# A change to a kernel

A Trainium2 kernel in raw Bass. Each change is traced through the code before it is run; then its result is given, and at the end why.

## The inputs

From the reference program:

~~~python
kernel_name = 'mk_flamingo_gated_d1_seqx_r8_055a3b'
~~~

The reference program's inputs, by name, type and shape:

~~~text
x: float32 [4, 256, 256]
ctx_2048: float32 [4, 256, 256]
g_xattn: float32 [1]
g_ffn: float32 [1]
L0_xattn_ln_w: float32 [256]
L0_xattn_ln_b: float32 [256]
L0_xattn_wq: float32 [2048, 256]
L0_xattn_wq_scale: float32 []
L0_xattn_q_in_scale: float32 [256]
L0_xattn_wqx: float32 [2048, 256]
L0_xattn_wqx_scale: float32 []
L0_xattn_qx_in_scale: float32 [256]
L0_xattn_wk: float32 [1024, 256]
L0_xattn_wk_scale: float32 []
L0_xattn_k_in_scale: float32 [256]
L0_xattn_wv: float32 [1024, 256]
L0_xattn_wv_scale: float32 []
L0_xattn_v_in_scale: float32 [256]
L0_xattn_w_kv_x: float32 [2048, 256]
L0_xattn_qln_w: float32 [128]
L0_xattn_qln_b: float32 [128]
L0_xattn_kln_w: float32 [128]
L0_xattn_kln_b: float32 [128]
L0_xattn_qxln_w: float32 [128]
L0_xattn_qxln_b: float32 [128]
L0_xattn_kxln_w: float32 [128]
L0_xattn_kxln_b: float32 [128]
L0_xattn_wproj: float32 [256, 4096]
L0_xattn_proj_w_scale: float32 []
L0_xattn_proj_in_scale: float32 []
L0_xattn_proj_smooth: float32 [4096]
L0_ffn_w_gate: float32 [256, 8]
L0_ffn_w1: float32 [8, 256, 512]
L0_ffn_w3: float32 [8, 256, 512]
L0_ffn_w2: float32 [8, 512, 256]
~~~

## The kernel

This version passes the check below. Parts that the changes do not touch are left out, as marked.

~~~python
from contextlib import ExitStack
import concourse.bass as bass
from concourse import mybir
P = 128
F32, F32R = mybir.dt.float32, mybir.dt.float32r
BF16, F16, I16 = mybir.dt.bfloat16, mybir.dt.float16, mybir.dt.int16
ALU = mybir.AluOpType
ACT = mybir.ActivationFunctionType
AX = mybir.AxisListType.X
EPS = 1e-5
FP8_MAX = 448.0
GRID = 2.0 ** -8
# ... lines 13 to 18 left out
def attention(nc, x, ctxT, wT, wkvT, wpT, cols, eye, acc, attn_gate, ident, col, half, spare, row_norm):
    B, S, H = x.shape
    T = B * S
    NT = T // P
    KT = H // P
    ST = S // P
    D = P
    G = 8
    BLK = 8 * D
    NC_C = 6
    HC = 2 * S
    es = ExitStack()
    with es:
        def sb(name, shape, dt=F32):
            return es.enter_context(nc.sbuf_tensor(name, shape, dt))
        def sem(name):
            return es.enter_context(nc.semaphore(name))
        def bank(name):
            return es.enter_context(nc.psum_tensor(name, [P, 512], F32))
        inv_in = sb("inv_in", [P, 8])
        inv_smooth = sb("inv_smooth", [P, 32])
        head_w = sb("head_w", [P, 8])
# ... lines 41 to 46 stand in the diff
        start = sb("start", [P, QN + NC_C * D // 2])
        xq = sb("xq", [P, 4, KT, T], F32R)
        ctx_hi = sb("ctx_hi", [P, KT, T], F32R)
        ctx_lo = sb("ctx_lo", [P, KT, T], F32R)
        w_raw = spare[:].rearrange("p (k c) -> p k c", k=KT)
# ... lines 52 to 56 left out
        w_scale = sb("w_scale", [P, KT, 8])
        w_mean = sb("w_mean", [P, KT, NC_C])
# ... lines 59 to 78 left out
        y_bf = sb("y_bf", [P, 2, 2 * S], BF16)
        y16 = sb("y16", [P, 2, 2 * S], F16)
        cq = sb("cq", [P, 2, 2, 2 * S], F32R)
        gate = sb("gate", [P, 4])
        pj_a, pj_b = bank("pj_a"), bank("pj_b")
        s_bank = [bank("s_0"), bank("s_1")]
        t_bank = [bank("t_0"), bank("t_1")]
        o_bank, acc_bank = bank("o_bank"), bank("acc_bank")
        cols_loaded = sem("cols_loaded")
        x_loaded = [sem(f"x_loaded_{c}") for c in range(3)]
        ctx_loaded = [sem(f"ctx_loaded_{c}") for c in range(3)]
        w_loaded, wp_loaded = sem("w_loaded"), sem("wp_loaded")
# ... lines 91 to 97 stand in the diff
        wp_hi_done, wp_ready = sem("wp_hi_done"), sem("wp_ready")
        pj_done, stats_ready, var_eps, rstd_ready, normq_done, normkv_done = (
            sem("pj_done"), sem("stats_ready"), sem("var_eps"), sem("rstd_ready"),
            sem("normq_done"), sem("normkv_done"))
        tq_done, aff_done, qhi_done, khi_done, ksplit_done, qsplit_done, xsplit_done = (
            sem("tq_done"), sem("aff_done"), sem("qhi_done"), sem("khi_done"), sem("ksplit_done"),
            sem("qsplit_done"), sem("xsplit_done"))
        scores_done, max_done, exp_done, rsum_ready, probs_ready = (
            sem("scores_done"), sem("max_done"), sem("exp_done"), sem("rsum_ready"), sem("probs_ready"))
        pt_done, pthi_done, ptlo_done = sem("pt_done"), sem("pthi_done"), sem("ptlo_done")
        pv_done, o_read, clip_done, grid_done, cq_done = (
            sem("pv_done"), sem("o_read"), sem("clip_done"), sem("grid_done"), sem("cq_done"))
        out_done, acc_read = sem("out_done"), sem("acc_read")
        gated, x_reloaded, x1_ready = sem("gated"), sem("x_reloaded"), sem("x1_ready")
        x1_stats, x1_mean, x1_eps, x1_rstd_ready = sem("x1_stats"), sem("x1_mean"), sem("x1_eps"), sem("x1_rstd_ready")
        act_gate, w_meaned, w_scales_ready = sem("act_gate"), sem("w_meaned"), sem("w_scales_ready")
        ones_set, inverted = sem("ones_set"), sem("inverted")
        pool_gate, sync_gate, var_eps0 = sem("pool_gate"), sem("sync_gate"), sem("var_eps0")
        W_DMAS = 6
        U = B * G
# ... lines 118 to 135 stand in the diff
            return not isinstance(unit, int) or unit < U
        def later(g, par, b, by):
# ... lines 138 to 147 stand in the diff
            wkv_v = wkvT.rearrange("(k p) c -> p k c", p=P)
            wp_v = wpT.rearrange("(n p) o -> p n o", p=P)
            def load_w(g):
                for blk, src, at, n in ((0, wq_v, g * 2 * D, 2), (2, wq_v, g * 2 * D + 2 * G * D, 2),
                                        (4, wq_v, g * D + 4 * G * D, 1), (7, wq_v, g * D + 5 * G * D, 1),
                                        (5, wkv_v, g * D, 1), (6, wkv_v, g * D + G * D, 1)):
                    sp.dma_start(w_raw[:, :, blk * D:(blk + n) * D],
                                 src[:, :, bass.ds(at, n * D)]).then_inc(w_loaded, 16)
            def load_wp(g):
                for a in range(2):
                    sp.dma_start(wp_raw[:, 2 * a:2 * a + 2, :],
                                 wp_v[:, bass.ds(g * 2 + a * 2 * G, 2), :]).then_inc(wp_loaded, 16)
            def load_x(c):
                t = slice(*chunks[c])
                sp.dma_start(acc[:, t], x.rearrange("b (s p) h -> p (b s) h", p=P)[:, t]).then_inc(x_loaded[c], 16)
# ... lines 163 to 182 left out
            sp.wait_ge(w_ready, G)
            sp.dma_start(x1, x.rearrange("b (s p) h -> p (b s) h", p=P)).then_inc(x_reloaded, 16)
        @block.tensor
        def _(pe):
            def project_q(v, par, b, st, to=pj_a, free=None):
                n = 2 * v + st if free is None else free
                t0 = (b * ST + st) * P
                if above(n, 0):
                    pe.wait_ge(normq_done, n)
# ... lines 192 to 196 left out
            def project_kv(v, par, b, st, to=pj_b, free=None):
                n = 2 * v + st if free is None else free
                t0 = (b * ST + st) * P
                if above(n, 0):
                    pe.wait_ge(normkv_done, n)
# ... lines 202 to 210 left out
            def scores(u, b, a, st):
# ... lines 212 to 226 left out
            def turn_probs(u, a, st):
# ... lines 228 to 236 left out
            def turn_heads(u, b, i, to=hd_bank):
                if i < 2:
                    pe.wait_ge((normq_done, normkv_done)[i], 2 * u + 2)
                if u > 0:
                    pe.wait_ge(aff_done, 3 * u + i)
# ... lines 242 to 246 left out
            def values(u, b, a):
# ... lines 248 to 274 left out
            def turn_input(c):
                pe.wait_ge(z_ready, c + 1)
                if c == 2:
                    pe.wait_ge(xq_y, 16)
                for k in range(KT):
                    for j, t in enumerate(range(*chunks[c])):
                        to = t_bank[c][:, (k * 2 + j) * P:(k * 2 + j + 1) * P] if c < 2 else t_bank[k][:, j * P:(j + 1) * P]
                        m = pe.transpose(to, acc[:, t, k * P:(k + 1) * P], ident[:])
                m.then_inc(zt_done, 1)
            pe.wait_ge(cols_loaded, 32)
            turn_input(0)
            turn_input(1)
            pe.wait_ge(xq_ready, 8)
            pe.wait_ge(w_ready, 1)
            for n in range(2):
                project_q(0, 0, 0, n, early_banks[n][0], 0)
# ... lines 291 to 307 stand in the diff
                bh = later(g, par, b, 1)[2]
                g1, p1, b1 = later(g, par, b, -1)
                g2, p2, b2 = later(g, par, b, -2)
                if above(u, 0):
                    turn_probs(u - 1, 1, 0)
                scores(u, b, 0, 0)
# ... lines 314 to 322 stand in the diff
                    project_q(u + 2, pv, bv, 0)
                if above(u, 0):
                    turn_probs(u - 1, 1, 1)
                if below(u + 2):
                    project_kv(u + 2, pv, bv, 0)
# ... lines 328 to 337 left out
                if below(u + 2):
                    project_q(u + 2, pv, bv, 1)
                    project_kv(u + 2, pv, bv, 1)
                values(u, b, 0)
                if above(u, 0):
# ... lines 343 to 349 stand in the diff
            values(U - 1, B - 1, 1)
            for st in range(ST):
                out_project(G - 1, 1, B - 1, U - 1, st)
        @block.scalar
        def _(act):
            def square_q(v, st, src=pj_a):
                act.wait_ge(pj_done, 2 * (2 * v + st) + 1)
                for j in range(4):
                    act.activation(sq_junk[:, j, :], src[:, j * D:(j + 1) * D], ACT.Square, scale=float(D) ** -0.5,
                                   accum_out=ssq[:, st, j:j + 1])
            def square_kv(v, b, st, src=pj_b):
                act.wait_ge(pj_done, 2 * (2 * v + st) + 2)
                for j in range(2):
                    act.activation(sq_junk[:, 4 + j, :], src[:, j * D:(j + 1) * D], ACT.Square, scale=float(D) ** -0.5,
                                   accum_out=ssq[:, st, 4 + j:5 + j])
                if st == 0 and above(v, B - 1):
                    act.wait_ge(pv_done, 2 * v - 2 * B + 2)
                act.copy(v_hi[:, b, st, :], src[:, 2 * D:4 * D]).then_inc(stats_ready, 1)
            def exps(u, a, st):
                f = 4 * u + 2 * a + st
                act.wait_ge(max_done, f + 1)
                if above(f, 1):
                    act.wait_ge(pt_done, f - 1)
                for h in range(2):
                    e = act.activation(probs[:, st, h * S:(h + 1) * S], s_bank[st][:, h * S:(h + 1) * S], ACT.Exp,
                                       bias=nmax[:, st, h:h + 1], accum_out=psumm[:, st, h:h + 1])
                e.then_inc(exp_done, 1)
            def probs_hi(u, a, st):
                act.wait_ge(pt_done, 4 * u + 2 * a + st + 1)
                act.copy(pt_hi[:, :, st * P:(st + 1) * P],
                         pt_bank[:].rearrange("p (n s) -> p n s", n=4)).then_inc(pthi_done, 1)
            def affine(u, i, src=hd_bank):
                act.wait_ge(tq_done, 3 * u + i + 1)
                at = (0, 2 * HC, HC)[i]
                for w, c0, n in (((0, 0, HC),), ((2, 0, S), (3, S, S)), ((1, 0, HC),))[i]:
                    m = act.activation(qk[:, at + c0:at + c0 + n], src[:, c0:c0 + n], ACT.Identity,
                                       scale=head_w[:, 2 * w:2 * w + 1], bias=head_w[:, 2 * w + 1:2 * w + 2])
                m.then_inc(aff_done, 1)
            def smooth(g, u, a):
# ... lines 389 to 393 left out
                    act.wait_ge(clip_done, n - 1)
                    if not isinstance(n, int):
                        act.sem_inc(act_gate, 1)
                for h in range(2):
                    m = act.activation(y_bf[:, a, h * S:(h + 1) * S], o_bank[:, h * S:(h + 1) * S], ACT.Copy,
# ... lines 399 to 408 stand in the diff
                act.copy(w_ring[:, par, 0, k, c0:c0 + BLK // 2], w_raw[:, k, c0:c0 + BLK // 2]).then_inc(w_hi_done, 1)
            act.wait_ge(cols_loaded, 32)
            act.activation(gate[:, 0:1], col[:, C_SCAL + S_GX:C_SCAL + S_GX + 1], ACT.Tanh).then_inc(gated, 1)
# ... lines 412 to 419 stand in the diff
                act.wait_ge(ctx_loaded[c], 16)
                t = slice(chunks[c][0] * P, chunks[c][1] * P)
                act.copy(ctx_hi[:, :, t], ctx_raw[:, :, t]).then_inc(ctx_hi_done, 1)
            def square(n):
                v, st = n // ST, n % ST
                if n >= 1:
                    act.wait_ge(stats_ready, n)
                if n >= 2:
                    act.wait_ge(rstd_ready, n - 1)
                square_q(v, st, early_banks[n][0])
                square_kv(v, v, st, early_banks[n][1])
# ... lines 431 to 460 stand in the diff
                    for n in ((c,) if g > 0 else (c, c + 1)):
                        if 0 <= n < 4:
                            weights_hi(g + 1, (g + 1) % 2, n)
            def step(g, par, b):
# ... lines 465 to 483 stand in the diff
                probs_hi(u, 0, 0)
                if below(u + 1):
                    affine(u + 1, 1)
                probs_hi(u, 0, 1)
                exps(u, 1, 0)
                if below(u + 2):
                    square_q(u + 2, 1)
# ... lines 491 to 497 stand in the diff
        @block.vector
        def _(dve):
            def head_bc(r, n):
                return r.rearrange("p (n o) -> p n o", o=1).broadcast_to([P, n, D])
            def normalise_q(v, b, st, src=pj_a):
                dve.wait_ge(rstd_ready, 2 * v + st + 1)
                dve.tensor_tensor(qn[:, b % 2, st, 0:4 * D].rearrange("p (n d) -> p n d", d=D),
                                  src[:].rearrange("p (n d) -> p n d", d=D), head_bc(rstd[:, st, 0:4], 4),
                                  ALU.mult).then_inc(normq_done, 1)
            def normalise_kv(v, b, st, src=pj_b):
                dve.wait_ge(rstd_ready, 2 * v + st + 1)
                dve.tensor_tensor(qn[:, b % 2, st, 4 * D:6 * D].rearrange("p (n d) -> p n d", d=D),
                                  src[:, 0:2 * D].rearrange("p (n d) -> p n d", d=D),
                                  head_bc(rstd[:, st, 4:6], 2), ALU.mult)
                dve.tensor_tensor(v_lo[:, b, st, :], src[:, 2 * D:4 * D], v_hi[:, b, st, :].bitcast(F32),
                                  ALU.subtract).then_inc(normkv_done, 1)
            def split_heads(u, b, i):
                c = slice(*((0, HC), (2 * HC, 3 * HC), (HC, 2 * HC))[i])
                if i == 1:
                    dve.wait_ge(aff_done, 3 * u + 2)
# ... lines 518 to 523 left out
            def row_max(u, a, st):
                dve.wait_ge(scores_done, 4 * u + 2 * a + st + 1)
                dve.tensor_reduce(nmax[:, st, :], s_bank[st][:].rearrange("p (h t) -> p h t", h=2), AX, ALU.max,
                                  negate=True).then_inc(max_done, 1)
            def row_sum(u, a, st):
                dve.wait_ge(exp_done, 4 * u + 2 * a + st + 1)
                dve.reciprocal(rsum[:, st, :], psumm[:, st, :]).then_inc(rsum_ready, 1)
            def probs_lo(u, a, st):
                dve.wait_ge(pthi_done, 4 * u + 2 * a + st + 1)
                c = slice(st * P, (st + 1) * P)
                dve.tensor_tensor(pt_lo[:, :, c], pt_bank[:].rearrange("p (n s) -> p n s", n=4),
                                  pt_hi[:, :, c].bitcast(F32), ALU.subtract).then_inc(ptlo_done, 1)
            def quantise(u, a):
# ... lines 537 to 540 left out
                dve.tensor_scalar(y16[:, a, :], y_bf[:, a, :], -CLIP, CLIP, ALU.max, ALU.min).then_inc(clip_done, 1)
                dve.wait_ge(clip_done, n + 1)
                dve.tensor_scalar(y16[:, a, :].bitcast(I16), y16[:, a, :].bitcast(I16), ROUND7, -ROUND7,
                                  ALU.add, ALU.add).then_inc(grid_done, 1)
            def accumulate(u, b):
                dve.wait_ge(out_done, u + 1)
                a = acc[:, b * ST:(b + 1) * ST, :].rearrange("p s h -> p (s h)")
                if u < B:
                    dve.tensor_copy(a, acc_bank[:]).then_inc(acc_read, 1)
                else:
                    dve.tensor_tensor(a, acc_bank[:], a, ALU.add).then_inc(acc_read, 1)
            def x1_tiles(b):
# ... lines 553 to 555 left out
                dve.wait_ge(acc_read, U - B + b + 1)
                for t in tiles:
                    dve.scalar_tensor_tensor(x1[:, t, :], acc[:, t, :], attn_gate[:, 0:1], x1[:, t, :],
                                             ALU.mult, ALU.add).then_inc(x1_ready, 1)
# ... lines 560 to 565 left out
            def x1_normalise(b):
                dve.wait_ge(x1_rstd_ready, b + 1)
                for t in range(b * ST, (b + 1) * ST):
                    dve.tensor_scalar(acc[:, t, :], x1[:, t, :], x1_mv[:, t, 0:1], x1_rstd[:, t:t + 1],
                                      ALU.subtract, ALU.mult).then_inc(row_norm, 1)
            def sum_weights(g, k):
                dve.wait_ge(w_loaded, 16 * W_DMAS * (g + 1))
                dve.tensor_reduce(w_sum[:, k], w_raw[:, k, 0:NC_C * D].rearrange("p (n d) -> p n d", d=D), AX,
                                  ALU.add).then_inc(w_summed, 1)
                dve.wait_ge(w_summed, KT * g + (1 - k if g == 0 else k) + 1)
                dve.tensor_scalar(w_mean[:, k], w_sum[:, k], -1.0 / D, None, ALU.mult).then_inc(w_meaned, 1)
            def centre_weights(g, k, blocks):
                dve.wait_ge(w_meaned, KT * g + (1 - k if g == 0 else k) + 1)
                for n in blocks:
                    w = w_raw[:, k, n * D:(n + 1) * D]
                    if n < NC_C:
                        m = dve.tensor_scalar(w, w, w_mean[:, k, n:n + 1], w_scale[:, k, n:n + 1], ALU.add, ALU.mult)
                    else:
                        m = dve.tensor_scalar(w, w, w_scale[:, k, n:n + 1], None, ALU.mult)
# ... lines 585 to 595 stand in the diff
                dve.wait_ge(x_loaded[c], 16)
                for t in tiles:
                    dve.bn_stats(stat6[:, t, :], acc[:, t, :]).then_inc(ln_chain, 1)
                dve.wait_ge(ln_chain, tiles[-1] + 1)
                for t in tiles:
                    m = dve.bn_aggr(mv[:, t, :], stat6[:, t, :])
                m.then_inc(ln_stats, 1)
            def row_normalise(c):
                dve.wait_ge(ln_rstd, c + 1)
                for t in range(*chunks[c]):
                    m = dve.tensor_scalar(acc[:, t, :], acc[:, t, :], mv[:, t, 0:1], lnr[:, t:t + 1], ALU.subtract, ALU.mult)
                m.then_inc(z_ready, 1)
# ... lines 608 to 615 stand in the diff
                dve.wait_ge(xq_clip, n + 1)
                dve.tensor_scalar(to, to, ROUND7, -ROUND7, ALU.add, ALU.add).then_inc(xq_grid, 1)
            def quantise_in(first, last):
                for n in range(first, last):
                    clip_in(n)
                    if n > first:
                        round_in(n - 1)
                round_in(last - 1)
            def ctx_rest(c):
                dve.wait_ge(ctx_hi_done, c + 1)
                t = slice(chunks[c][0] * P, chunks[c][1] * P)
                dve.tensor_tensor(ctx_lo[:, :, t], ctx_raw[:, :, t], ctx_hi[:, :, t].bitcast(F32),
                                  ALU.subtract).then_inc(ctx_split, 1)
            dve.memset(half[:], -0.5).then_inc(ones_set, 1)
            dve.memset(w_scale[:], 1.0).then_inc(ones_set, 1)
# ... lines 631 to 638 left out
            dve.tensor_scalar(inv_smooth[:], inv_smooth[:], GRID, None, ALU.mult)
            for i in range(4):
                v = inv_in[:, i * KT:(i + 1) * KT]
                dve.scalar_tensor_tensor(in_scale[:, i * KT:(i + 1) * KT], v, GRID, col[:, C_LNW:C_LNW + KT], ALU.mult, ALU.mult)
                m = dve.scalar_tensor_tensor(in_shift[:, i * KT:(i + 1) * KT], v, GRID, col[:, C_LNB:C_LNB + KT],
# ... lines 644 to 697 stand in the diff
                    centre_weights(g + 2, 0, ((0, 1, 2, 3), (4, 5, 7))[place])
                if b == 0 and g > 0 and g + 1 < G:
                    centre_weights(g + 1, 1, ((0, 1, 2, 3), (4, 5, 7))[place])
# ... lines 701 to 725 stand in the diff
                    for c in ((0, 1) if g == 0 else (2,)):
# ... lines 727 to 733 stand in the diff
                probs_lo(u, 0, 0)
                if below(u + 2):
                    normalise_kv(u + 2, bv, 0)
                row_max(u, 1, 0)
                row_max(u, 1, 1)
# ... lines 739 to 750 left out
                if g + 1 < G and g > 0 and b == 0:
                    for c in (0, 1):
                        weights_lo(g + 1, 1 - par, c)
                if g + 1 < G and b == 1:
# ... lines 755 to 761 stand in the diff
            probs_lo(U - 1, 1, 1)
            x1_tiles(B - 2)
            quantise(U - 1, 1)
            x1_normalise(B - 3)
# ... lines 766 to 770 left out
        def _(pool):
# ... lines 772 to 775 left out
            def power(v, st):
                n = 2 * v + st
                wait(stats_ready, n + 1)
                pool.tensor_scalar(rstd[:, st, 0:6], ssq[:, st, 0:6], EPS, 1.0, ALU.add, ALU.mult).then_inc(var_eps, 1)
                wait(var_eps, n + 1)
                pool.tensor_tensor(rstd[:, st, 0:6], rstd[:, st, 0:6], half[:, 0:6], ALU.pow).then_inc(rstd_ready, 1)
            def scale_probs(u, a, st):
                wait(rsum_ready, 4 * u + 2 * a + st + 1)
                for h in range(2):
                    c = slice(h * S, (h + 1) * S)
                    m = pool.tensor_scalar(probs[:, st, c], probs[:, st, c], rsum[:, st, h:h + 1], 1.0,
                                           ALU.mult, ALU.mult)
                m.then_inc(probs_ready, 1)
            def heads_hi(u, b, i):
                wait(aff_done, 3 * u + i + 1)
                c = slice(i // 2 * HC, (i // 2 + 1) * HC)
                pool.tensor_scalar(qk_hi[:, b % 2, c], qk[:, c], 1.0, 1.0, ALU.mult, ALU.mult).then_inc(qhi_done, 1)
# ... lines 793 to 798 left out
            def x1_power(b):
                pool.wait_ge(x1_mean, (b + 1) * ST)
                r = x1_rstd[:, b * ST:(b + 1) * ST]
                pool.tensor_scalar(r, x1_mv[:, b * ST:(b + 1) * ST, 1], EPS, 1.0, ALU.add, ALU.mult).then_inc(x1_eps, 1)
                pool.wait_ge(x1_eps, b + 1)
                pool.tensor_tensor(r, r, half[:, 0:ST], ALU.pow).then_inc(x1_rstd_ready, 1)
            def wp_hi(g, par, a):
                if a == 0:
                    wait(wp_loaded, 32 * (g + 1))
                    if above(g, 1):
                        wait(out_done, 4 * (g - 1))
                n = slice(2 * a, 2 * a + 2)
                pool.tensor_scalar(wp_ring[:, par, 0, n], wp_raw[:, n], 1.0, 1.0, ALU.mult, ALU.mult).then_inc(wp_hi_done, 1)
            def wp_lo(g, par, a):
                wait(wp_hi_done, 2 * g + a + 1)
                n = slice(2 * a, 2 * a + 2)
                m = pool.tensor_tensor(wp_ring[:, par, 1, n], wp_raw[:, n], wp_ring[:, par, 0, n].bitcast(F32),
                                       ALU.subtract)
                if a == 1:
                    m.then_inc(wp_ready, 1)
            def row_power(c):
                t = slice(*chunks[c])
                pool.wait_ge(ln_stats, c + 1)
# ... lines 822 to 827 stand in the diff
                pool.tensor_scalar(to, y, 1.0 / GRID, 1.0, ALU.mult, ALU.mult).then_inc(xq_ready, 1)
# ... lines 829 to 870 stand in the diff
                if isinstance(u, int) and u == U - 1:
# ... lines 872 to 892 stand in the diff
            x1_power(B - 2)
            widen(U - 1, B - 1, 1)
            x1_power(B - 1)
def experts(nc, w_gate, w1, w3, w2, tables, out, acc, attn_gate, ident, col, half, spare, row_norm, x_hat, row_sum, SLOTS):
    NT, H = acc.shape[1:]
    E, _, I = w1.shape
    KT, IT = H // P, I // P
    TOP = 2
    CAP = 30.0
    es = ExitStack()
    with es:
        def sb(name, shape, dt=F32):
            return es.enter_context(nc.sbuf_tensor(name, shape, dt))
        def sem(name):
            return es.enter_context(nc.semaphore(name))
# ... lines 908 to 926 left out
        before = sb("before", [P, P], BF16)
# ... lines 928 to 961 left out
        gw_loaded, e_loaded = sem("gw_loaded"), sem("e_loaded")
        xnt_turned, xnt_ready = sem("xnt_turned"), sem("xnt_ready")
        logits_done, capped, routed, exped = sem("logits_done"), sem("capped"), sem("routed"), sem("exped")
# ... lines 965 to 976 left out
        def steps(eng, step):
            for n in range(3):
                step(n, n % 2)
            with eng.Fori(0, (SLOTS - 7) // 2) as pair:
                step(2 * pair + 3, 1)
                step(2 * pair + 4, 0)
            for n in range(SLOTS - 4, SLOTS):
                step(n, n % 2)
# ... lines 985 to 1012 left out
        def _(pe):
# ... lines 1014 to 1091 left out
            def step(n, par):
# ... lines 1093 to 1105 left out
        def _(act):
# ... lines 1107 to 1114 left out
            act.activation(cap[:], y_bank[0][:, 0:NT * E].rearrange("p (t e) -> p t e", e=E), ACT.Tanh,
                           scale=1.0 / CAP).then_inc(capped, 1)
# ... lines 1117 to 1125 left out
            def step(n, par):
# ... lines 1127 to 1138 left out
        def _(dve):
# ... lines 1140 to 1222 left out
            def step(n, par):
                dve.wait_ge(silu_done, n + 1)
                dve.wait_ge(h_done, 2 * n + 2)
                if least(n, 2):
                    dve.wait_ge(ht_done, n - 1)
                dve.tensor_tensor(hid[:, par, :], h3_bank[par][:], act_h[:, par, :], ALU.mult).then_inc(hid_ready, 1)
                if least(n, 1):
                    take_y(n - 1, 1 - par)
# ... lines 1231 to 1258 left out
def block_kernel(nc, x, ctxT, wT, wkvT, wpT, cols, eye, w_gate, w1, w3, w2, tables, out):
    B, S, H = x.shape
    slots = slot_count(B * S, w1.shape[0])
    x_hat = nc.dram_tensor("x_hat", [B * S + P, H], F32).ap()
    row_sum = nc.dram_tensor("row_sum", [B * S + P, H], F32).ap()
    with (
        nc.sbuf_tensor("acc", [P, B * S // P, H], F32) as acc,
        nc.sbuf_tensor("attn_gate", [P, 1], F32) as attn_gate,
        nc.sbuf_tensor("ident", [P, P], F32) as ident,
        nc.sbuf_tensor("col", [P, N_COLS], F32) as col,
        nc.sbuf_tensor("half", [P, 8], F32) as half,
        nc.sbuf_tensor("spare", [P, B * S // P * H], F32) as spare,
# ... lines 1271 to 1281 left out
    earlier = np.tril(np.ones((experts, experts), np.float32), -1)
# ... lines 1283 to 1323 left out
~~~

## The check

Each version is built for the chip and then run in the instruction-level simulator with its race detector on. The run must end, and the outputs must be finite and agree with the reference within bounds. A version can fail by a data race, a semaphore race, a deadlock, NaN or inf, wrong values, a read of memory that it has not written, or a refusal by the build. The simulator fills memory that was never written with NaN and refuses most reads of bytes that still belong to an earlier tile.

## Change 1, to the kernel above

~~~diff
--- before.py
+++ after.py
@@ -41,6 +41,7 @@
         stat6 = sb("stat6", [P, NT, 6])
         mv = sb("mv", [P, NT, 2])
         lnr = sb("lnr", [P, NT])
+        ln_mr = sb("ln_mr", [P, NT])
         in_scale = sb("in_scale", [P, 8])
         in_shift = sb("in_shift", [P, 8])
         QN = 2 * ST * NC_C * D
@@ -91,7 +92,7 @@
         consts_ready, ln_stats, ln_chain, ln_rstd = sem("consts_ready"), sem("ln_stats"), sem("ln_chain"), sem("ln_rstd")
         z_ready, zt_done = sem("z_ready"), sem("zt_done")
         xq_y, xq_clip, xq_grid, xq_ready = sem("xq_y"), sem("xq_clip"), sem("xq_grid"), sem("xq_ready")
-        first_centred = sem("first_centred")
+        ln_shift_part, ln_shift = sem("ln_shift_part"), sem("ln_shift")
         ctx_hi_done, ctx_split = sem("ctx_hi_done"), sem("ctx_split")
         w_summed, w_centred = sem("w_summed"), sem("w_centred")
         w_hi_done, w_ready = sem("w_hi_done"), sem("w_ready")
@@ -118,18 +119,20 @@
         pt_bank, hd_bank = t_bank
         early_banks = ((pj_a, pj_b), s_bank, (o_bank, acc_bank), (pj_a, pj_b))
         chunks = ((0, 2), (2, 4), (4, 8))
-        y_bf_all = y_bf[:].rearrange("p a s -> p (a s)")
-        y16_all = y16[:].rearrange("p a s -> p (a s)")
+        homes = (start[:, 0:4 * HC // 2], start[:, QN // 2:QN // 2 + 4 * HC // 2])
         def input_tile(n):
             c = min(n // 8, 2)
-            i, w, slots = n - 8 * c, (chunks[c][1] - chunks[c][0]) * P, 4 if c < 2 else 2
-            typ, k, slot = i // KT, i % KT, i % slots
-            src = t_bank[c][:, k * w:(k + 1) * w] if c < 2 else t_bank[k][:]
-            slot = slice(slot * w, (slot + 1) * w)
+            i, w = n - 8 * c, (chunks[c][1] - chunks[c][0]) * P
+            typ, k = (i // KT, i % KT) if c < 2 else (i % 4, i // 4)
+            if c < 2:
+                src = t_bank[c][:, k * w:(k + 1) * w]
+                y, y_int = (homes[c].bitcast(d)[:, i * w:(i + 1) * w] for d in (BF16, F16))
+            else:
+                src = t_bank[k][:]
+                home = (y_bf, y16)[i % 2]
+                y, y_int = (home[:, i // 2 % 2, :].bitcast(d) for d in (BF16, F16))
             to = xq[:, typ, k, chunks[c][0] * P:chunks[c][1] * P]
-            return c, typ * KT + k, src, y_bf_all[:, slot], y16_all[:, slot], to
-        def slot_users(n):
-            return n - 3 if n < 16 else (14, 16)[n - 16] if n < 18 else n - 1
+            return c, typ * KT + k, src, y, y_int, to
         def above(value, least):
             return not isinstance(value, int) or value > least
         def below(unit):
@@ -138,10 +141,9 @@
             n = b + by
             return (g + n // B, (par + n // B) % 2, n % B)
         block = es.enter_context(nc.Block())
-        def steps(eng, step):
-            for g in range(G):
-                for b in range(B):
-                    step(g, g % 2, b)
+        def steps(step):
+            for u in range(1, U):
+                step(u // B, u // B % 2, u % B)
         @block.sync
         def _(sp):
             wq_v = wT.rearrange("(k p) c -> p k c", p=P)
@@ -291,17 +293,34 @@
                 if n == 0:
                     pe.wait_ge(ctx_split, 1)
                 project_kv(0, 0, 0, n, early_banks[n][1], 0)
-            turn_input(2)
             pe.wait_ge(xq_ready, 16)
             pe.wait_ge(ctx_split, 2)
             project_q(1, 0, 1, 0, o_bank, 0)
             project_kv(1, 0, 1, 0, acc_bank, 0)
-            project_q(1, 0, 1, 1, pj_a, 1)
-            project_kv(1, 0, 1, 1, pj_b, 1)
+            turn_input(2)
             turn_heads(0, 0, 0, s_bank[0])
             turn_heads(0, 0, 1, s_bank[1])
-            pe.wait_ge(xq_y, 24)
-            turn_heads(0, 0, 2)
+            turn_heads(0, 0, 2, pj_b)
+            project_q(1, 0, 1, 1, pj_a, 1)
+            scores(0, 0, 0, 0)
+            scores(0, 0, 0, 1)
+            project_kv(1, 0, 1, 1, pj_b, 1)
+            pe.wait_ge(xq_y, 20)
+            turn_probs(0, 0, 0)
+            scores(0, 0, 1, 0)
+            scores(0, 0, 1, 1)
+            turn_probs(0, 0, 1)
+            pe.wait_ge(xq_ready, 24)
+            pe.wait_ge(ctx_split, 3)
+            project_q(2, 0, 2, 0, o_bank, 3)
+            project_kv(2, 0, 2, 0, acc_bank, 3)
+            turn_heads(1, 1, 0)
+            turn_heads(1, 1, 1)
+            project_q(2, 0, 2, 1, pj_a, 4)
+            project_kv(2, 0, 2, 1, pj_b, 4)
+            pe.wait_ge(normq_done, 5)
+            values(0, 0, 0)
+            turn_heads(1, 1, 2)
             def step(g, par, b):
                 u = 4 * g + b
                 gv, pv, bv = later(g, par, b, 2)
@@ -314,9 +333,6 @@
                 scores(u, b, 0, 1)
                 if below(u + 1):
                     turn_heads(u + 1, bh, 0)
-                if u == 0:
-                    pe.wait_ge(xq_ready, 24)
-                    pe.wait_ge(ctx_split, 3)
                 if below(u + 2):
                     if bv == 0:
                         pe.wait_ge(w_ready, gv + 1)
@@ -343,7 +359,7 @@
                     out_project(g1, p1, b1, u - 1, 0)
                 if below(u + 1):
                     turn_heads(u + 1, bh, 2)
-            steps(pe, step)
+            steps(step)
             turn_probs(U - 1, 1, 0)
             out_project(G - 1, 1, B - 2, U - 2, 1)
             turn_probs(U - 1, 1, 1)
@@ -399,10 +415,7 @@
                                        scale=inv_smooth[:, bass.ds(g * 2 + a * 16 + h, 1)])
                 m.then_inc(o_read, 1)
             def weights_hi(g, par, c):
-                if g == 0:
-                    act.wait_ge((w_centred, first_centred)[c // 2], 1)
-                else:
-                    act.wait_ge(w_centred, 2 * g + c // 2)
+                act.wait_ge(w_centred, 2 * g + (1 - c // 2 if g == 0 else c // 2) + 1)
                 if c == 0 and g > 1:
                     act.wait_ge(pj_done, 16 * (g - 1))
                 k, c0 = c // 2, (c % 2) * BLK // 2
@@ -412,8 +425,8 @@
             def affine_in(n):
                 c, col_i, src, to, _, _ = input_tile(n)
                 act.wait_ge(zt_done, c + 1)
-                if n >= 4:
-                    act.wait_ge(xq_clip, slot_users(n))
+                if n >= 20:
+                    act.wait_ge(xq_ready, n - 3)
                 act.activation(to, src, ACT.Identity, scale=in_scale[:, col_i:col_i + 1],
                                bias=in_shift[:, col_i:col_i + 1]).then_inc(xq_y, 1)
             def split_ctx(c):
@@ -431,30 +444,44 @@
             act.wait_ge(consts_ready, 1)
             for n in range(8):
                 affine_in(n)
-            split_ctx(0)
-            for n in range(8, 12):
-                affine_in(n)
+            weights_hi(0, 0, 2)
+            weights_hi(0, 0, 3)
             weights_hi(0, 0, 0)
             weights_hi(0, 0, 1)
-            for n in range(12, 16):
+            split_ctx(0)
+            for n in range(8, 16):
                 affine_in(n)
-            weights_hi(0, 0, 2)
-            weights_hi(0, 0, 3)
             split_ctx(1)
             square(0)
+            square(1)
+            act.wait_ge(ln_shift, 1)
+            for t in range(*chunks[2]):
+                m = act.activation(acc[:, t, :], acc[:, t, :], ACT.Identity, scale=lnr[:, t:t + 1], bias=ln_mr[:, t:t + 1])
+            m.then_inc(z_ready, 1)
             split_ctx(2)
-            square(1)
+            square(2)
+            affine(0, 0, s_bank[0])
+            affine(0, 1, s_bank[1])
+            act.wait_ge(ctx_split, 3)
+            affine(0, 2, pj_b)
             for n in range(16, 20):
                 affine_in(n)
-            act.wait_ge(ctx_split, 2)
-            affine(0, 0, s_bank[0])
-            affine(0, 1, s_bank[1])
+            exps(0, 0, 0)
             for n in range(20, 24):
                 affine_in(n)
-            square(2)
-            act.wait_ge(ctx_split, 3)
-            affine(0, 2)
+            exps(0, 0, 1)
             square(3)
+            probs_hi(0, 0, 0)
+            exps(0, 1, 0)
+            probs_hi(0, 0, 1)
+            exps(0, 1, 1)
+            square_q(2, 0, o_bank)
+            square_kv(2, 2, 0, acc_bank)
+            affine(1, 0)
+            affine(1, 1)
+            square_q(2, 1)
+            square_kv(2, 2, 1)
+            smooth(0, 0, 0)
             def prepare(g, b, place):
                 if g + 1 < G and b < 2:
                     c = 2 * b + place if g > 0 else (b - 1) * 9 + 2 * place
@@ -465,19 +492,20 @@
                 u = 4 * g + b
                 bv = (b + 2) % B
                 g1 = later(g, par, b, -1)[0]
-                if above(u, 0):
-                    affine(u, 2)
+                affine(u, 2)
+                if above(u, 0):
                     probs_hi(u - 1, 1, 0)
                 prepare(g, b, 0)
                 if below(u + 1):
                     affine(u + 1, 0)
-                exps(u, 0, 0)
-                if above(u, 0):
+                if above(u, 0):
+                    exps(u, 0, 0)
                     probs_hi(u - 1, 1, 1)
                 if below(u + 2):
                     square_q(u + 2, 0)
                     square_kv(u + 2, bv, 0)
-                exps(u, 0, 1)
+                if above(u, 0):
+                    exps(u, 0, 1)
                 prepare(g, b, 1)
                 if above(u, 0):
                     smooth(g1, u - 1, 1)
@@ -491,7 +519,7 @@
                     square_kv(u + 2, bv, 1)
                 exps(u, 1, 1)
                 smooth(g, u, 0)
-            steps(act, step)
+            steps(step)
             probs_hi(U - 1, 1, 0)
             probs_hi(U - 1, 1, 1)
             smooth(G - 1, U - 1, 1)
@@ -585,11 +613,11 @@
                 if n == 7:
                     m.then_inc(w_centred, 1)
             def weights_lo(g, par, c):
-                dve.wait_ge(w_hi_done, 4 * g + c + 1)
+                dve.wait_ge(w_hi_done, 4 * g + ((c + 2) % 4 if g == 0 else c) + 1)
                 k, c0 = c // 2, (c % 2) * BLK // 2
                 m = dve.tensor_tensor(w_ring[:, par, 1, k, c0:c0 + BLK // 2], w_raw[:, k, c0:c0 + BLK // 2],
                                       w_ring[:, par, 0, k, c0:c0 + BLK // 2].bitcast(F32), ALU.subtract)
-                if c == 3:
+                if c == (1 if g == 0 else 3):
                     m.then_inc(w_ready, 1)
             def row_stats(c):
                 tiles = range(*chunks[c])
@@ -608,8 +636,6 @@
             def clip_in(n):
                 _, _, _, y, to, _ = input_tile(n)
                 dve.wait_ge(xq_y, n + 1)
-                if n >= 4:
-                    dve.wait_ge(xq_ready, slot_users(n))
                 dve.tensor_scalar(to, y, -CLIP, CLIP, ALU.max, ALU.min).then_inc(xq_clip, 1)
             def round_in(n):
                 to = input_tile(n)[4].bitcast(I16)
@@ -644,54 +670,62 @@
                                              ALU.mult, ALU.mult)
             m.then_inc(consts_ready, 1)
             row_normalise(0)
+            row_stats(1)
             dve.wait_ge(ones_set, 2)
             for i, blks in enumerate(((0, 1), (2, 3), (4,), (7,))):
                 for n in blks:
                     m = dve.tensor_tensor(w_scale[:, :, n], col[:, C_INS + i * KT:C_INS + (i + 1) * KT],
                                           col[:, C_SCAL + i:C_SCAL + i + 1].broadcast_to([P, KT]), ALU.mult)
             m.then_inc(w_scales_ready, 1)
-            row_stats(1)
-            quantise_in(0, 3)
-            row_normalise(1)
-            quantise_in(3, 5)
-            dve.wait_ge(w_scales_ready, 1)
             sum_weights(0, 1)
             sum_weights(0, 0)
-            quantise_in(5, 8)
-            centre_weights(0, 0, (0, 1, 2, 3, 4, 5, 7))
-            ctx_rest(0)
-            quantise_in(8, 10)
+            row_normalise(1)
+            quantise_in(0, 8)
+            weights_lo(0, 0, 2)
+            weights_lo(0, 0, 3)
             weights_lo(0, 0, 0)
             weights_lo(0, 0, 1)
+            ctx_rest(0)
+            quantise_in(8, 16)
             row_stats(2)
-            quantise_in(10, 13)
-            weights_lo(0, 0, 2)
-            weights_lo(0, 0, 3)
-            row_normalise(2)
-            quantise_in(13, 16)
             ctx_rest(1)
             normalise_q(0, 0, 0, early_banks[0][0])
             normalise_kv(0, 0, 0, early_banks[0][1])
-            ctx_rest(2)
             normalise_q(0, 0, 1, early_banks[1][0])
             normalise_kv(0, 0, 1, early_banks[1][1])
-            quantise_in(16, 20)
+            ctx_rest(2)
             split_heads(0, 0, 0)
             split_heads(0, 0, 1)
-            quantise_in(20, 24)
+            split_heads(0, 0, 2)
+            quantise_in(16, 18)
+            row_max(0, 0, 0)
+            row_max(0, 0, 1)
+            quantise_in(18, 20)
+            row_sum(0, 0, 0)
             normalise_q(1, 1, 0, early_banks[2][0])
             normalise_kv(1, 1, 0, early_banks[2][1])
-            split_heads(0, 0, 2)
-            normalise_q(1, 1, 1, early_banks[3][0])
-            normalise_kv(1, 1, 1, early_banks[3][1])
+            quantise_in(20, 24)
+            row_sum(0, 0, 1)
+            probs_lo(0, 0, 0)
+            row_max(0, 1, 0)
+            row_max(0, 1, 1)
+            normalise_q(1, 1, 1)
+            normalise_kv(1, 1, 1)
+            probs_lo(0, 0, 1)
+            row_sum(0, 1, 0)
+            row_sum(0, 1, 1)
+            for k in range(KT):
+                sum_weights(1, k)
+            normalise_q(2, 2, 0, o_bank)
+            normalise_kv(2, 2, 0, acc_bank)
+            split_heads(1, 1, 0)
+            split_heads(1, 1, 1)
             dve.wait_ge(gated, 1)
             dve.tensor_tensor(gate[:, 1:2], col[:, C_SCAL + S_PROJ:C_SCAL + S_PROJ + 1],
                               col[:, C_SCAL + S_PIN:C_SCAL + S_PIN + 1], ALU.mult).then_inc(gated, 1)
             dve.wait_ge(gated, 2)
             dve.tensor_tensor(attn_gate[:], gate[:, 0:1], gate[:, 1:2], ALU.mult).then_inc(gated, 1)
             def prepare(g, b, place):
-                if g == 0 and b == 0:
-                    centre_weights(1, place, (0, 1, 2, 3, 4, 5, 7))
                 if b == 2 and g + 2 < G and place > 0:
                     sum_weights(g + 2, place)
                 if b == 3 and g + 2 < G:
@@ -701,25 +735,24 @@
             def step(g, par, b):
                 u = 4 * g + b
                 bv, bh = (b + 2) % B, (b + 1) % B
-                if u == 0:
-                    for k in range(KT):
-                        sum_weights(1, k)
                 prepare(g, b, 0)
                 if above(u, 0):
                     quantise(u - 1, 0)
-                if below(u + 1) and above(u, 0):
+                if below(u + 1):
                     normalise_q(u + 1, bh, 1)
                 if above(u, 0):
                     probs_lo(u - 1, 1, 0)
-                row_max(u, 0, 0)
-                if below(u + 1) and above(u, 0):
+                if above(u, 0):
+                    row_max(u, 0, 0)
+                if below(u + 1):
                     normalise_kv(u + 1, bh, 1)
-                row_max(u, 0, 1)
+                if above(u, 0):
+                    row_max(u, 0, 1)
                 if above(u, 0):
                     probs_lo(u - 1, 1, 1)
-                row_sum(u, 0, 0)
-                if above(u, 0):
-                    split_heads(u, b, 2)
+                if above(u, 0):
+                    row_sum(u, 0, 0)
+                split_heads(u, b, 2)
                 if below(u + 1):
                     split_heads(u + 1, bh, 0)
                 if g + 1 < G and b == 1:
@@ -727,7 +760,8 @@
                         weights_lo(g + 1, 1 - par, c)
                 if b == 2 and g + 2 < G:
                     sum_weights(g + 2, 0)
-                row_sum(u, 0, 1)
+                if above(u, 0):
+                    row_sum(u, 0, 1)
                 prepare(g, b, 1)
                 if below(u + 2):
                     normalise_q(u + 2, bv, 0)
@@ -755,7 +789,7 @@
                     for c in ((2, 3) if g == 0 else (3,)):
                         weights_lo(g + 1, 1 - par, c)
                 row_sum(u, 1, 1)
-            steps(dve, step)
+            steps(step)
             probs_lo(U - 1, 1, 0)
             quantise(U - 1, 0)
             accumulate(U - 2, B - 2)
@@ -822,6 +856,20 @@
                 pool.tensor_scalar(lnr[:, t], mv[:, t, 1], 1.0 + EPS, EPS * EPS, ALU.mult, ALU.add).then_inc(var_eps0, 1)
                 pool.wait_ge(var_eps0, c + 1)
                 pool.tensor_tensor(lnr[:, t], lnr[:, t], half[:, t], ALU.pow).then_inc(ln_rstd, 1)
+            def row_shift():
+                t = slice(*chunks[2])
+                pool.wait_ge(ln_rstd, 3)
+                pool.tensor_tensor(ln_mr[:, t], mv[:, t, 0], lnr[:, t], ALU.mult).then_inc(ln_shift_part, 1)
+                pool.wait_ge(ln_shift_part, 1)
+                pool.tensor_scalar(ln_mr[:, t], ln_mr[:, t], -1.0, 1.0, ALU.mult, ALU.mult).then_inc(ln_shift, 1)
+            def centre(g, k):
+                pool.wait_ge(w_meaned, KT * g + (1 - k if g == 0 else k) + 1)
+                pool.wait_ge(w_scales_ready, 1)
+                for n in range(NC_C):
+                    w = w_raw[:, k, n * D:(n + 1) * D]
+                    pool.tensor_scalar(w, w, w_mean[:, k, n:n + 1], w_scale[:, k, n:n + 1], ALU.add, ALU.mult)
+                w = w_raw[:, k, 7 * D:8 * D]
+                pool.tensor_scalar(w, w, w_scale[:, k, 7:8], 1.0, ALU.mult, ALU.mult).then_inc(w_centred, 1)
             def widen_in(n):
                 y, to = input_tile(n)[4:]
                 pool.wait_ge(xq_grid, n + 1)
@@ -829,42 +877,46 @@
             pool.wait_ge(ones_set, 1)
             row_power(0)
             row_power(1)
-            for n in range(6):
-                widen_in(n)
-            pool.wait_ge(w_meaned, 1)
-            pool.wait_ge(w_scales_ready, 1)
-            for n in (0, 1, 2, 3, 4, 5):
-                w = w_raw[:, 1, n * D:(n + 1) * D]
-                pool.tensor_scalar(w, w, w_mean[:, 1, n:n + 1], w_scale[:, 1, n:n + 1], ALU.add, ALU.mult)
-            pool.tensor_scalar(w_raw[:, 1, 7 * D:8 * D], w_raw[:, 1, 7 * D:8 * D], w_scale[:, 1, 7:8], 1.0, ALU.mult,
-                               ALU.mult).then_inc(first_centred, 1)
-            for n in range(6, 10):
+            centre(0, 1)
+            centre(0, 0)
+            for n in range(16):
                 widen_in(n)
             row_power(2)
-            for n in range(10, 16):
-                widen_in(n)
+            row_shift()
             power(0, 0)
             pool.wait_ge(normkv_done, 1)
             power(0, 1)
-            for n in range(16, 20):
-                widen_in(n)
+            wp_hi(0, 0, 0)
+            wp_hi(0, 0, 1)
             heads_hi(0, 0, 0)
-            for n in range(20, 24):
-                widen_in(n)
             pool.wait_ge(normkv_done, 2)
             power(1, 0)
             heads_hi(0, 0, 2)
+            for n in range(16, 20):
+                widen_in(n)
+            scale_probs(0, 0, 0)
+            for n in range(20, 24):
+                widen_in(n)
+            scale_probs(0, 0, 1)
+            pool.wait_ge(normkv_done, 3)
             power(1, 1)
+            scale_probs(0, 1, 0)
+            wp_lo(0, 0, 0)
+            power(2, 0)
+            heads_hi(1, 1, 0)
+            centre(1, 0)
+            centre(1, 1)
+            power(2, 1)
+            wp_lo(0, 0, 1)
             def step(g, par, b):
                 u = 4 * g + b
                 b1, bh = (b - 1) % B, (b + 1) % B
                 prep = below(4 * g + 4)
                 if above(u, 0):
                     scale_probs(u - 1, 1, 1)
-                    heads_hi(u, b, 2)
+                heads_hi(u, b, 2)
+                if above(u, 0):
                     widen(u - 1, b1, 0)
-                if u < 2:
-                    wp_hi(0, 0, u)
                 if prep:
                     if b >= 2:
                         wp_hi(g + 1, 1 - par, b - 2)
@@ -872,21 +924,21 @@
                     x1_power(0)
                 if below(u + 1):
                     heads_hi(u + 1, bh, 0)
-                scale_probs(u, 0, 0)
+                if above(u, 0):
+                    scale_probs(u, 0, 0)
                 if below(u + 2):
                     power(u + 2, 0)
-                scale_probs(u, 0, 1)
+                if above(u, 0):
+                    scale_probs(u, 0, 1)
                 if above(u, 0):
                     widen(u - 1, b1, 1)
                 scale_probs(u, 1, 0)
                 if below(u + 2):
                     power(u + 2, 1)
-                if u < 2:
-                    wp_lo(0, 0, u)
                 if prep:
                     if b >= 2:
                         wp_lo(g + 1, 1 - par, b - 2)
-            steps(pool, step)
+            steps(step)
             scale_probs(U - 1, 1, 1)
             widen(U - 1, B - 1, 0)
             x1_power(B - 3)
~~~

### Trace

1. Hunks in order:
- `ln_mr` [P,8] is added.
- `first_centred` goes; `ln_shift_part` and `ln_shift` come.
- `input_tile` puts chunks 0 and 1 in `start`, and chunk 2 in four slots of `y_bf`/`y16`.
- `steps` starts at u=1.
- The PE prologue unrolls unit 0. It uses `pj_b` for `turn_heads(0, 0, 2)` and `o_bank`/`acc_bank` for unit 2.
- ACT changes its `w_centred` and `xq_ready` waits, normalises chunk 2 and unrolls unit 0.
- DVE changes the `w_hi_done` counts and the `w_ready` source, drops slot waits and reorders.
- Pool gains `row_shift`, `centre`, early `wp_hi`/`wp_lo` and unit 0.

2. Shapes: chunks end at 8, so NT=8. With B=4, S=256, ST=2 and KT=2, HC=512 and QN=3072. `start` has 3456 floats. The homes are floats 0:1024 and 1536:2560, each 2048 two-byte elements. With w=256 and i=7 the slice ends at 2048, so it fits. Clip now reads bf16 and writes fp16 at identical addresses with equal width, so no shifted overlap arises.

3. Who else writes the homes? The aliases of `start` are in left-out lines; its size matches `qn` plus bf16 `sq_junk`. On that layout unit 0 writes floats 0:1536. `normalise_q(0,0,0)` follows `rstd_ready`, `stats_ready`, `pj_done` and PE's `xq_ready` 8, so widening of n=0..7 is complete. Unit 1 writes from float 1536; its projection follows `xq_ready` 16. Both homes are drained first.

4. Chunk 2 slots: n=16..19 use four different halves. n=20 reuses slot 0 and waits `xq_ready` 17; n=23 waits 20. These are exactly the widenings of 16 and 19. The column stays `typ * KT + k`, and sources are `t_bank[0]` for 16..19 and `t_bank[1]` for 20..23. `turn_probs(0,0,0)` on bank 0 follows `xq_y` 20; `turn_heads(1,1,0)` on bank 1 follows `xq_ready` 24. `smooth(0,0,0)` needs `values`, also after 24, before touching `y_bf`.

5. Weights, g=0: Pool centres k=1, then k=0. ACT c=2,3 wait `w_centred` 1 and c=0,1 wait 2. DVE waits `w_hi_done` 1,2,3,4 in order 2,3,0,1, and c=1 signals `w_ready`. `sum_weights` waits 1 then 2 in that same order. For g=1 Pool waits `w_meaned` 3 and 4, and ACT waits `w_centred` 3 and 4. Can DVE's g=2 increment be confused with Pool's? The weights must pass g=1 hi/lo, `w_ready`, a reload and summing first, assuming the left-out load waits unchanged. DVE's removed `w_scales_ready` wait is covered by Pool centre, ACT hi and DVE `w_hi_done`.

6. Row normalisation: Pool writes mean times rstd, waits `ln_shift_part`, negates and signals `ln_shift`. ACT then writes tiles 4..7 as x*rstd-mean*rstd. `z_ready` becomes 3 on the last tile. DVE made values 1 and 2 before `row_stats(2)`, on which this chain depends. The operands are legal fp32 [P,1] pointers.

7. The wait `ctx_split` 2 before `affine(0,0)` is gone. `square(2)` precedes it and needs `pj_done` 5, and PE issued that projection after `ctx_split` 2. The wait for 3 before `affine(0,2)` stays. However, `ctx_rest(2)` now follows normalisation of (0,1), so affine 0 and 1 no longer inherit count 3. The old explicit wait asked only 2 for their ranges, which suits a ctx buffer whose k=0 chunk 2 is floats 512:1024. The alias line is left out; no printed conflict follows.

8. Banks. `pj_b` takes `turn_heads(0,0,2)` after `normkv_done` 2, so its old kv tile is read. Next `project_kv(1,1)` waits only `normkv_done` 1. Can it overwrite before `affine(0,2,pj_b)` reads? Both `scores(0,0,0,*)` precede it and need the heads produced by that affine; their waits are left out but serve the steady loop for the same operands. `s_bank[0]` and `s_bank[1]` close by the same data chain. `o_bank` takes unit 2 after `normq_done` 3, and `values` waits 5. `acc_bank` is read by `normkv_done` 5; step 1's `project_kv(3,...)` waits 6 before `out_project`.

9. Statistics: `square_q(2,0)` needs `pj_done` 9, behind `normq_done` 3 and thus `rstd_ready` 3; its `ssq` half is free. `square_q(2,1)` gets `normq_done` 4. Pool `power(2,0)` and `power(2,1)` follow copies needing `pj_done` 10 and 12, behind `normkv_done` 3 and 4. Bank order gives v=1 counts 5..8 and v=2 counts 9..12, as ACT expects.

10. Deadlock walk. PE's unit 1 first half comes before `turn_input(2)`, so `square(2)` can run. ACT signals `z_ready` 3 before it needs `tq_done` 1. DVE takes tiles 16,17, then maxima needing `scores_done` 1,2; PE scores need no later DVE item. ACT exp 0 follows `affine_in(19)`, and Pool widens 16..19 before scaling, releasing ACT's n=20..23. ACT `square(3)` needs `rstd_ready` 2 and `pj_done` 8, both issued. Pool `power(1,1)` waits `normkv_done` 3, which DVE gives before `probs_lo(0,0,0)`. DVE maxima (0,1) need PE's second scores, which need exps (0,0,*). Pool `power(2,0)` needs ACT's `o_bank` square, after exps (0,1,*), all fed. PE's `normq_done` 5 needs `rstd_ready` 5, for which DVE waits after the g=1 sums.

11. Loop join: u=1 starts with `turn_probs(0,1,0)`; Pool begins with `scale_probs(0,1,1)`, DVE with `quantise(0,0)` and `normalise_q(2,2,1)`, ACT with `affine(1,2)`. Unit 0 supplied `exp_done` 4, `tq_done` 6, `aff_done` 5, `stats_ready` 6 and `rstd_ready` 6. At u=31 the guards are unchanged. No unit 0 item is missing or doubled. Early `wp_hi` relies on a left-out load; its buffer counts remain 1,2 then lo 1,2.

12. Forecast: all counts and cross-engine chains close. The riskiest new access is `project_kv(1, 0, 1, 1, pj_b, 1)` over the turned heads; the intervening `scores(0, 0, 0, 0)` closes it. The remaining uncertainty is left-out aliases and load waits.

Verdict before the run: it passes the check (chance of passing: 80 in 100).

### Result

The version failed with a data race.

~~~text
PsumBankConflict: PSUM bank conflict (core 0): PE WRITE(pj_b) and the earlier Activation READ(pj_b) both use PSUM bank 1, partitions 0-31, and nothing orders them: the earlier instruction is Activation instruction #53 and engine PE is only synchronized with Activation instructions through #52.
Prior Instruction I-5179 : ACT Activation wait:S[tq_done]>=3 out=[dt.float32@shared_set+1536:[[2560, 128], [1, 512]]] in=[dt.float32@pj_b_set:[[512, 128], [1, 512]], dt.float32@head_w_set+3:[[8, 128], [1, 1]], dt.float32@head_w_set+2:[[8, 128], [1, 1]], 0] func=ActivationFunctionType.Identity  update:S[aff_done]++1
Current Instruction I-257 :  PE Matmult wait:S[normkv_done]>=1 out=[dt.float32@pj_b_set:[[512, 128], [1, 128]]] in=[dt.float32r@w_ring_set+512:[[8192, 128], [1, 128]], dt.float32r@xq_set+4480:[[8192, 128], [1, 128]]] start_tensor_calc=True stop_tensor_calc=False tile_size=(128, 128) tile_position=(0, 0) 
~~~

## Trying a fix

`turn_heads(0, 0, 2, pj_b)`, newly placed on the projection bank, is read by ACT's `affine(0, 2, pj_b)`: activation #53, `tq_done` 3, `head_w` columns 2 and 3. PE's `project_kv(1, 0, 1, 1, pj_b, 1)` waits only `normkv_done` 1. Step 8 lets the scores of `a=0` close this, but `affine(0, 2)` writes `qk[HC:2*HC]`, the query pair that `heads_hi(0, 0, 2)` copies; the steady loop issues `scores(u, b, 0, 0)` without it, so those scores likely need only heads 0 and 1, which is #52. A repair can order the projection after `aff_done` 3. A wait just before it leaves both scores free of that wait. `turn_heads(1, 1, 0)` already waits for 3, and the `s_bank` reads are heads 0 and 1, so no further place needs it.

~~~diff
--- before.py
+++ after.py
@@ -305,4 +305,5 @@
             scores(0, 0, 0, 0)
             scores(0, 0, 0, 1)
+            pe.wait_ge(aff_done, 3)
             project_kv(1, 0, 1, 1, pj_b, 1)
             pe.wait_ge(xq_y, 20)
~~~

`aff_done` 3 is raised by the very activation that reads `pj_b`, so the write is ordered after it. ACT reaches that activation with work PE has already issued, plus `ctx_split` 3, which DVE gives before its first maximum; no cycle appears. The fourth increment needs a later PE turn, so the count stays clear. The remaining risk is a second fault hidden behind this one, in the left-out aliases or the early output-weight load. Chance of passing: 80 in 100.

The patched version passed the check.

The run confirms that waiting for `aff_done` 3 closes the race, and the check found no later fault behind it; the patched version was not run on a chip. The wait cures the fault and holds back only PE work from `project_kv(1, 0, 1, 1, pj_b, 1)` on, so that projection no longer overlaps `affine(0, 2, pj_b)`. The same wait before `scores(0, 0, 0, 0)` would also order it, but earlier. What the scores need was inferred, because their body is left out. The message agrees: after both scores PE is ordered only through activation #52, the last one of `affine(0, 1)`.

## Why change 1 failed

The rule is the check's: two engines that use one PSUM bank and the same partitions need an order between them. A chip would be at risk too. The Trainium skill's page "PSUM — Partial Sum Buffer" says that a TensorE write and a ScalarE read in one bank and quadrant at the same time raise `PSUM_COLLISION`, and that the read then mostly returns wrong data. A projection that lands before the read would also replace the heads in `pj_b`. Before change 1, `turn_heads(0, 0, 2)` used the default `hd_bank`, so `pj_b` held no heads.

The trace in hindsight. Step 8 went wrong. It asked the right question about `project_kv` overwriting `pj_b`, then answered that both `scores(0,0,0,*)` need the heads of that affine. The body of `scores` is left out, and step 8 leaned on waits it could not see instead of the column ranges in the printed `affine`.

Those ranges, with scores called for a=0 and a=1 separately, point to item 2 as the a=1 query. Its first user is then `scores(0, 0, 1, 0)`, which PE issues after `project_kv`.

Step 12 repeats the false closing, though it picked the guilty access as the riskiest. Step 7 rested on a context layout that is not printed and said so; the patched version leaves those waits as they are and passes, so nothing speaks against its conclusion.

To carry over. When a PSUM bank is lent to a new user in an unrolled prologue, check that the next writer is ordered after that user's last read. If a call in between is taken as the order, check from the column ranges that this call consumes that very item.
